# A change to a kernel

A Trainium2 kernel in raw Bass. Each change is traced through the code before it is run; then its result is given, and at the end why.

## The inputs

From the reference program:

~~~python
kernel_name = 'mk_gnn_resnorm_d4_gnn_r64_4beec7'
~~~

The reference program's inputs, by name, type and shape:

~~~text
x: float32 [100000, 64]
src: int32 [50000]
dst: int32 [50000]
edge_attr_32: float32 [50000, 32]
L0_gnn_ws0: float32 [64, 128]
L0_gnn_wn0: float32 [64, 128]
L0_gnn_b0: float32 [128]
L0_gnn_ws1: float32 [128, 128]
L0_gnn_wn1: float32 [128, 128]
L0_gnn_b1: float32 [128]
L0_gnn_ws2: float32 [128, 64]
L0_gnn_wn2: float32 [128, 64]
L0_gnn_b2: float32 [64]
L1_gnn_W1: float32 [64, 64]
L1_gnn_b1: float32 [64]
L1_gnn_W2: float32 [64, 64]
L1_gnn_b2: float32 [64]
L2_gnn_W1: float32 [64, 64]
L2_gnn_b1: float32 [64]
L2_gnn_W2: float32 [64, 64]
L2_gnn_b2: float32 [64]
L3_gnn_mW1: float32 [160, 128]
L3_gnn_mb1: float32 [128]
L3_gnn_mW2: float32 [128, 64]
L3_gnn_mb2: float32 [64]
L3_gnn_uW1: float32 [128, 128]
L3_gnn_ub1: float32 [128]
L3_gnn_uW2: float32 [128, 64]
L3_gnn_ub2: float32 [64]
~~~

## The kernel

This version passes the check below. Parts that the changes do not touch are left out, as marked.

~~~python
import concourse.bass as bass
from concourse import mybir
from contextlib import ExitStack
F32, BF16, I32, U8 = mybir.dt.float32, mybir.dt.bfloat16, mybir.dt.int32, mybir.dt.uint8
ALU = mybir.AluOpType
ACT = mybir.ActivationFunctionType
AX = mybir.AxisListType
P = 128
NT = 16
BN = P * NT
GT = 8
ET = 8
HT = 4
D = 64
H = 128
DE = 32
EPS = 1e-5
# ... lines 18 to 23 stand in the diff
        self.nb = -(-nodes // BN) + 1
        self.nb += self.nb % 2
        self.tiles = self.nb * NT
        self.etiles = self.nb * ET
        assert self.etiles * P >= edges
        self.ix_columns = -(-self.etiles // IX) * IX
        self.rows = self.nb * BN
        assert nodes < self.rows - BN
        self.pad_node = (self.nb - 1) * BN
        self.wide = -(-(self.tiles + NT) // P) * P
def build(nc, z, a, out):
    ctx = ExitStack()
    NB = z.nb
    def sb(name, shape, dt=F32):
        return ctx.enter_context(nc.sbuf_tensor(name, shape, dt))
    def dram(name, shape, dt=F32):
        return nc.dram_tensor(name, shape, dt).ap()
    sets = [[ctx.enter_context(nc.semaphore(f"set{k}_{i}")) for i in range((78, 66)[k])] for k in range(2)]
    names, current = {}, [0]
    soft, base, first = {}, {}, [0]
# ... lines 44 to 46 left out
    def S(name):
        if name in POOL_DMAS:
            key = kept(name)
            if key not in soft:
                soft[key] = ctx.enter_context(nc.semaphore(key))
            return soft[key]
        if name not in names:
            names[name] = sets[current[0]][len(names)]
        return names[name]
# ... lines 56 to 63 left out
    def start_at_one(sp, semaphores):
        for s in semaphores:
            sp.sem_clear(s)
            sp.sem_inc(s, 1)
    def now(uses):
        return uses + (1 + first[0])
    def before(uses):
        return uses + first[0]
    def landed(name, uses, dmas=1):
        return uses * (16 * dmas) + (16 * dmas + since(name))
    s1_t, n1_t = dram("s1_t", [z.rows, H]), dram("n1_t", [z.rows, H])
    s2_t, n2_t = dram("s2_t", [z.rows, D]), dram("n2_t", [z.rows, D])
    x1_t, y1_t, y2_t = (dram(n, [z.rows, D]) for n in ("x1_t", "y1_t", "y2_t"))
# ... lines 77 to 97 stand in the diff
    w0 = sb("w0", [P, H])
    w1 = sb("w1", [P, 2 * H])
    w2 = sb("w2", [P, H])
    wg1, wg2, wi1, wi2 = (sb(n, [P, P]) for n in ("wg1", "wg2", "wi1", "wi2"))
    wm1 = sb("wm1", [P, H])
    wm1e = sb("wm1e", [P, H])
    wm2 = sb("wm2", [P, P])
    wu1, wu2 = sb("wu1", [P, H]), sb("wu2", [P, P])
    b0c, bg1c, bi1c, bm1c, bu1c = (sb(n, [P, 1]) for n in ("b0c", "bg1c", "bi1c", "bm1c", "bu1c"))
    b1r, b2r, bg2r, bi2r, bm2r, bu2r = (
        sb(n, [P, w]) for n, w in (("b1r", H), ("b2r", D), ("bg2r", D), ("bi2r", D), ("bm2r", D), ("bu2r", D)))
    ps_all = ctx.enter_context(nc.psum_tensor("ps_all", [P, 8 * 512], F32))
# ... lines 110 to 117 stand in the diff
    load_b = [work(f"load_b{u}", NT * D * 4) for u in range(2)]
    store_a = [work(f"store_a{u}", NT * H * 4) for u in range(2)]
    store_b = [work(f"store_b{u}", NT * H * 4) for u in range(2)]
# ... lines 121 to 124 left out
    bytes8 = [sb(f"bytes8_{u}", [P, HOT], U8) for u in range(2)]
# ... lines 126 to 128 left out
    def setup():
        pro = ExitStack()
        def tb(name, shape, dt=F32):
            return pro.enter_context(nc.sbuf_tensor(name, shape, dt))
# ... lines 133 to 135 left out
        def part(n, dt=I32):
            v = ring_i[:, used[0]:used[0] + n]
            used[0] += n
            assert used[0] <= RING_H
            return v if dt == I32 else v.bitcast(dt)
        src_i, dst_i, nxt_i = part(E), part(E), part(E)
        t_i, u_i, v_i = part(E), part(E), part(E)
        hi_f, lo_f, gt_f = part(E, F32), part(E, F32), part(E, F32)
# ... lines 144 to 161 stand in the diff
        NW = z.wide // P
        with nc.Block() as block:
            n_loads = [0]
            @block.sync
            def _(sp):
# ... lines 167 to 192 left out
                    load(b[0:D, :], col(n))
                    load(b[D:P, :], col(n))
                for b, n in ((b1r, "L0_gnn_b1"), (b2r, "L0_gnn_b2"), (bg2r, "L1_gnn_b2"), (bi2r, "L2_gnn_b2"),
# ... lines 196 to 220 stand in the diff
                pool.memset(tri[:, :], 1.0).then_inc(S("poolc"), 1)
                pool.wait_ge(S("poolc"), 1)
                pool.affine_select(out=tri[:, :], in_=tri[:, :], compare_op=ALU.is_gt, fill=0.0, base=0,
# ... lines 224 to 226 left out
                pool.affine_select(out=ident[:, :], in_=ident[:, :], compare_op=ALU.not_equal, fill=1.0, base=0,
                                   pattern=[[-1, P]], channel_multiplier=1).then_inc(S("poolc"), 1)
                pool.iota(iota_i[:, :], pattern=[[1, P]], base=0, channel_multiplier=0).then_inc(S("iotas"), 1)
# ... lines 230 to 236 stand in the diff
                        pool.wait_ge(S("winf"), c - 1)
                    for k, ix in enumerate((kw, kw2)):
                        pool.indirect_dma_start(
                            out=win_g[:, c % 2, k, :], out_offset=None, in_=a["dst_rows"],
                            in_offset=bass.IndirectOffsetOnAxis(ap=ix[:, c:c + 1], axis=0)).then_inc(S(f"wing{c % 2}"), 16)
            @block.vector
            def _(ve):
                k = [0]
                def step(ins):
                    k[0] += 1
                    ins.then_inc(S("chain"), 1)
                    ve.wait_ge(S("chain"), k[0])
                V = nc.vector
                for w in (wg1, wg2, wi1, wi2, wm1e, wm2, wu2):
                    last = V.memset(w[:, :], 0.0)
                last.then_inc(S("zeroed"), 1)
# ... lines 253 to 281 left out
                for s in range(steps):
                    if s >= 2:
                        ve.wait_ge(S("hist"), s - 1)
                    for d, v in enumerate((hi_f, lo_f)):
                        V.tensor_tensor(oh[:, s % 2, d, :, :],
                                        i32_f.unsqueeze(1).to_broadcast([P, CH, 32]),
                                        v[:, s * CH:(s + 1) * CH].unsqueeze(2).to_broadcast([P, CH, 32]),
                                        ALU.is_equal).then_inc(S("ohs"), 1)
                ve.wait_ge(S("hist"), steps)
                C, INC, EXC, ENDS, A, B, CC, DD = range(8)
                step(V.tensor_copy(sc[:, C, :], ps[0][0:32, 0:32]))
                step(V.tensor_tensor_scan(sc[:, INC, :], ones[0:32, :], sc[:, C, :], 0.0, ALU.mult, ALU.add))
                V.tensor_copy(sc[:, 10, 0:1], sc[:, INC, 31:32]).then_inc(S("tot"), 1)
                ve.wait_ge(S("rowp"), 1)
                step(V.tensor_copy(sc[:, 10, 1:2], ps[1][0:32, 0:1]))
                step(V.tensor_scalar(sc[:, ENDS, :], sc[:, INC, :], sc[:, 10, 1:2], None, ALU.add))
                step(V.tensor_tensor(sc[:, EXC, :], sc[:, ENDS, :], sc[:, C, :], ALU.subtract))
# ... lines 299 to 306 stand in the diff
                step(V.tensor_scalar(sc[:, CC, :], sc[:, DD, :], float(2 * ET - 2), None, ALU.is_gt))
                step(V.tensor_tensor(sc[:, B, :], sc[:, B, :], sc[:, CC, :], ALU.add))
                step(V.tensor_scalar(sc[:, CC, :], sc[:, DD, :], float(-ET), None, ALU.is_lt))
                step(V.tensor_tensor(sc[:, B, :], sc[:, B, :], sc[:, CC, :], ALU.add))
                step(V.tensor_scalar(sc[:, CC, :], sc[:, 11, :], float(z.tiles - NT), None, ALU.is_lt))
                step(V.tensor_tensor(sc[:, B, :], sc[:, B, :], sc[:, CC, :], ALU.mult))
                step(V.tensor_reduce(viol[0:32, 1:2], sc[:, B, :], AX.X, ALU.add))
                V.tensor_tensor(viol[:, 2:3], viol[:, 0:1], viol[:, 1:2], ALU.add).then_inc(S("viol"), 1)
# ... lines 315 to 336 stand in the diff
                for s in range(steps):
                    pe.wait_ge(S("ohs"), 2 * s + 2)
                    for k in range(CH):
                        last = pe.matmul(ps[0][0:32, 0:32], oh[:, s % 2, 0, k, :], oh[:, s % 2, 1, k, :],
                                         start=(s + k == 0), stop=(s == steps - 1 and k == CH - 1))
                    last.then_inc(S("hist"), 1)
                pe.wait_ge(S("tot"), 1)
                pe.wait_ge(S("poolc"), 4)
                pe.matmul(ps[1][0:32, 0:1], tri[:, :], sc[:, 10, 0:1], start=True, stop=True).then_inc(S("rowp"), 1)
                pe.wait_ge(S("viol"), 1)
                pe.matmul(ps[2][0:1, 0:1], viol[:, 2:3], ones[:, 0:1], start=True, stop=True).then_inc(S("violp"), 1)
                for c in range(NW):
# ... lines 349 to 355 stand in the diff
    g_rows, g_old = work("g_rows", H * 4), work("g_old", H * 4)
    g_new, g_same, g_low = work("g_new", H * 4), work("g_same", P * 4), work("g_low", P * 4)
    g_mask = sb("g_mask", [P, P])
    g_dst = sb("g_dst", [P, P], I32)
# ... lines 360 to 362 left out
    class General:
        def __init__(self, sums, width, table=None, direct=None):
            self.sums, self.width, self.table, self.direct = sums, width, table, direct
        def sync(self, sp):
            W = self.width
            sp.wait_ge(S("g_zero"), now(0))
            with sp.Fori(0, z.nb) as m:
                sp.dma_start(block_of(self.sums, m, W), store_a[0][:, 0:NT * W]).then_inc(S("g_cleared"), 16)
            def tile(m, t):
                k = m * ET + t
                sp.wait_ge(S("g_same"), before(k))
                sp.dma_start(g_dst[:, :], a["dst_rows"][bass.ds(k, 1), :].rearrange("o e -> (o e)").partition_broadcast(P)).then_inc(S("g_dst"), 16)
# ... lines 375 to 381 left out
        def gpsimd(self, pool):
            W = self.width
# ... lines 384 to 406 left out
        def vector(self, ve):
            W = self.width
# ... lines 409 to 415 left out
                def step(ins):
                    c[0] += 1
                    ins.then_inc(S("g_chain"), 1)
                    ve.wait_ge(S("g_chain"), before(k * 6 + c[0]))
# ... lines 420 to 434 left out
        def tensor(self, pe):
            W = self.width
# ... lines 437 to 458 left out
    def bodies(eng, body, by=2, behind=2):
# ... lines 460 to 465 left out
    def exists(m):
        return not isinstance(m, int) or m < NB
# ... lines 468 to 478 left out
    def gather_pool(pool, table, W, pitch, parts):
        def block(m, v, i, c):
            if v % 4 == 0:
                pool.wait_ge(S("ix"), landed("ix", c))
            if not isinstance(m, int) or m >= 2:
                pool.wait_ge(S(f"rows{v % 2}"), landed(f"rows{v % 2}", i - 1, ET))
            n = ET // len(parts)
            for k, summed in enumerate(parts):
# ... lines 487 to 489 left out
                for t in range(k * n, k * n + n):
                    at = v * ET + t
                    pool.indirect_dma_start(
                        out=slot_rows(at, W, pitch), out_offset=None, in_=table,
                        in_offset=bass.IndirectOffsetOnAxis(ap=ix_now[:, at:at + 1], axis=0)).then_inc(S(f"rows{v % 2}"), 16)
        for m in range(min(RB, NB)):
            block(m, m, m // 2, m // 4)
        n = max(NB - RB, 0) // RB
        if n:
            with pool.Fori(1, n + 1) as it:
                for v in range(RB):
# ... lines 501 to 532 stand in the diff
    def tiles3(ap, W=D):
        return ap.rearrange("p (j w) -> p j w", w=W)
    def per_node(table, m, q):
        return table[:, bass.ds(m * NT + q * GT, GT)].unsqueeze(2).to_broadcast([P, GT, D])
    def row(b, W=D, n=GT):
# ... lines 538 to 540 left out
    def norm_center(ve, m, pre, act_groups=()):
        V = nc.vector
        for q in range(2):
            ve.wait_ge(S(f"pre{q}"), now(m))
            V.tensor_reduce(stat[:, q, 0, :], tiles3(pre(q)), AX.X, ALU.add).then_inc(S(f"rs{q}"), 1)
        for q in range(2):
# ... lines 547 to 549 left out
            V.tensor_scalar(stat[:, q, 1, :], stat[:, q, 0, :], -1.0 / D, None, ALU.mult).then_inc(S(f"nm{q}"), 1)
# ... lines 551 to 555 left out
    def norm_square(act, m, q, pre, by_act=False, adds=False):
        A = nc.scalar
        if by_act:
            act.wait_ge(S(f"nm{q}"), now(m))
            for j in range(GT):
                last = A.activation(store_a[1][:, (NT + q * GT + j) * D:(NT + q * GT + j + 1) * D], pre(q)[:, j * D:(j + 1) * D], ACT.Square,
                                    bias=stat[:, q, 1, j:j + 1], accum_out=stat[:, q, 2, j:j + 1])
            last.then_inc(S(f"vs{q}"), 1)
        elif adds:
            act.wait_ge(S(f"xc{q}"), now(m))
            act.wait_ge(S(f"sd{q}"), before(m))
            for j in range(GT):
                last = A.activation(sq[q][:, j * D:(j + 1) * D], tmp[0][q][:, j * D:(j + 1) * D], ACT.Square,
# ... lines 569 to 578 left out
    def norm_apply(act, m, q, pre, to):
        act.wait_ge(S(f"shift{q}"), now(m))
        for j in range(GT):
            last = nc.scalar.activation(group(to, q)[:, j * D:(j + 1) * D], pre(q)[:, j * D:(j + 1) * D], ACT.Identity,
                                        bias=stat[:, q, 5, j:j + 1], scale=stat[:, q, 4, j:j + 1])
        last.then_inc(S(f"out{q}"), 1)
    def norm_var(ve, m, act_groups=()):
# ... lines 586 to 589 left out
    def norm_out(ve, m, to, act_groups=()):
        V = nc.vector
# ... lines 592 to 603 left out
    class Pass:
        ahead = 3
        double = True
        W = D
        pitch = D
# ... lines 609 to 625 left out
        def next_index(self, sp, m, i, v):
            if v % 4 == 2 and exists(m + 6):
                c = m // 4 if isinstance(m, int) else self.chunk
                for k in range(2):
                    name = f"{self.rows_signal}{k}"
                    sp.wait_ge(S(name), landed(name, i, self.rows_dmas))
                sp.wait_ge(S("ix"), landed("ix", c + 1, self.lists))
# ... lines 633 to 635 left out
        def sync_loop(self, sp, windows):
# ... lines 637 to 647 left out
            def next_inputs(m, u):
                if exists(m + 2):
                    for name in self.consumed:
                        sp.wait_ge(S(name), now(m))
# ... lines 652 to 663 stand in the diff
                    self.sync_hot_first(sp, m, i, u)
                for table, buf, W, signals in self.stores:
                    for name in signals:
                        sp.wait_ge(S(name), now(m))
                    sp.dma_start(block_of(table, m, W), buf[u][:, 0:NT * W]).then_inc(S(f"put{u}"), 16)
# ... lines 669 to 687 left out
        def inputs_in(self, eng, i, u):
            eng.wait_ge(S(f"in{u}"), landed(f"in{u}", i, len(self.loads)))
        def stored(self, eng, i, u):
            eng.wait_ge(S(f"put{u}"), before(i * 16 * len(self.stores)))
        def sums_here(self, ve, m, i, u, q, windows):
            if windows:
                ve.wait_ge(S(f"agg{q}"), now(m))
# ... lines 695 to 702 stand in the diff
            return ps[q]
        def bank_free(self, pe, m, q):
            pe.wait_ge(S(f"mean{q}"), before(m))
        def collect(self, pe, m, i, u, q, places):
# ... lines 707 to 710 left out
            pe.wait_ge(S(f"hot{q}"), now(m))
            self.bank_free(pe, m, q)
            sums(pe, range(q * GT, q * GT + GT), lambda j, n: self.bank(u, q)[:, (j % GT) * D:(j % GT + n) * D],
                 D, self.hot_at(u), places).then_inc(S(f"agg{q}"), 1)
        def hot_at(self, u):
            return RING_D + u * HOT if self.double else RING_H
        hot_used = ("agg0", "agg1")
        from_kept = False
        tensor_behind = 2
        def hot(self, ve, m, u, q, windows):
            if windows and exists(m) and not self.from_kept:
# ... lines 722 to 728 stand in the diff
        def load_kept(self, sp, m, u):
            sp.dma_start(bytes8[u][:, :], kept_block(m)).then_inc(S(f"kept{u}"), 16)
        def load_kept_first(self, sp):
            for m in range(4):
                if m >= 2:
                    for q in range(2):
                        sp.wait_ge(S(f"hot{q}"), now(m - 2))
                self.load_kept(sp, m, m % 2)
        def load_kept_next(self, sp, m, u):
            if exists(m + 4):
                for q in range(2):
                    sp.wait_ge(S(f"hot{q}"), now(m + 2))
                self.load_kept(sp, m + 4, u)
        def widen_group(self, act, m, i, u, q, windows):
            if not windows or not exists(m):
                return
            act.wait_ge(S(f"kept{u}"), landed(f"kept{u}", i))
            if not isinstance(m, int) or m >= 2:
                act.wait_ge(S(self.hot_used[q]), before(m - 1))
            nc.scalar.activation(hot_matrices(self.hot_at(u), q), kept_matrices(u, q), ACT.Copy).then_inc(S(f"hot{q}"), 1)
# ... lines 749 to 811 left out
    def pair_transposes(pe, src, bank):
        for r in range(GT // 2):
            last = pe.transpose(bank[:, r * P:(r + 1) * P], src[:, r * P:(r + 1) * P], ident[:, :])
        return last
    def pair_products(pe, lhs, w, bank):
        for r in range(GT // 2):
            last = pe.matmul(bank[:, r * P:(r + 1) * P], lhs[:, r * P:(r + 1) * P], w[:, :], start=True, stop=True)
        return last
    class Sage2(Pass):
# ... lines 821 to 824 left out
            return ps[q + 6 * u]
        def bank_free(self, pe, m, q):
            if not isinstance(m, int) or m >= 2:
# ... lines 828 to 833 stand in the diff
        def load_kept_after(self, sp, back, m, u):
            for q in range(2):
                sp.wait_ge(S(f"hot{q}"), now(m - back))
# ... lines 837 to 842 left out
        def gather_in(self, ve, m, i, u, windows):
# ... lines 844 to 847 left out
            for q in range(2):
                agg = self.sums_here(ve, m, i, u, q, windows)
                ve.wait_ge(S(f"xc{q}"), before(m))
                V.tensor_tensor(tiles3(tmp[1][q][:, :]), tiles3(agg), per_node(invdeg, m, q), ALU.mult).then_inc(S(f"mean{q}"), 1)
# ... lines 852 to 966 left out
        def front(self, pe, m, i, u, windows, places=None):
# ... lines 968 to 984 left out
            self.front(pe, *later(m, i, u), windows, places)
    class Gcn2(Pass):
# ... lines 987 to 992 stand in the diff
            if not isinstance(m, int) or m >= 2:
                pe.wait_ge(S(f"mean{q}"), before(m - 1))
        def pre(self, u):
            return lambda q: (tmp[1], sq)[u][q][:, :]
        def take_block(self, ve, m, i, u, windows):
# ... lines 998 to 1005 left out
            for q in range(2):
                ve.wait_ge(S(f"mean{q}"), now(m))
                ve.wait_ge(S(f"out{q}"), before(m - 1) if exists_before(m) else before(0))
                V.tensor_tensor(tiles3(self.pre(u)(q)), tiles3(tmp[0][q][:, :]), per_node(dis, m, q), ALU.mult).then_inc(S(f"scaled{q}"), 1)
# ... lines 1010 to 1040 left out
                self.collect(pe, *later(m, i, u), 1, self.places(m + 1, 1))
            self.front(pe, *later(m, i, u), windows)
    class Gin(Pass):
# ... lines 1044 to 1049 stand in the diff
            self.inputs_in(ve, i, u)
            agg = self.sums_here(ve, m, i, u, q, windows)
            ve.wait_ge(S(f"tr{q}"), before(m))
            nc.vector.tensor_tensor(load_a[q][:, 0:GT * D], agg, group(load_b[u], q), ALU.add).then_inc(S(f"mean{q}"), 1)
        def vector(self, ve, m, i, u, windows):
# ... lines 1055 to 1057 left out
            for q in range(2):
                ve.wait_ge(S(f"mm{q}"), now(m))
                ve.wait_ge(S(f"out{q}"), before(m))
                V.tensor_tensor(tiles3(tmp[0][q][:, :]), tiles3(ps[6 + q]), row(bi2r), ALU.add).then_inc(S(f"sum{q}"), 1)
            for q in range(2):
                ve.wait_ge(S(f"last{q}"), now(m))
                V.scalar_tensor_tensor(tmp[1][q][:, :], group(load_b[u], q), 2.0, tmp[1][q][:, :], ALU.mult, ALU.add).then_inc(S(f"pre{q}"), 1)
# ... lines 1065 to 1123 left out
    CT = 4
    def tile_transposes(pe, src, bank):
        for r in range(CT):
            last = pe.transpose(bank[:, r * P:(r + 1) * P], src[:, r * P:(r + 1) * P], ident[:, :])
        return last
    def tile_products(pe, lhs, w, bank):
        for r in range(CT):
            last = pe.matmul(bank[:, r * P:(r + 1) * P], lhs[:, r * P:(r + 1) * P], w, start=True, stop=True)
        return last
    class Chunks(Pass):
# ... lines 1134 to 1140 stand in the diff
            if c == 0:
                self.rows_in(pe, i, u)
            if c % 2 == 0:
                pe.wait_ge(S(f"hot{c // 2}"), now(m))
            pe.wait_ge(S(f"mean{c}"), before(m))
            W = self.pitch
            sums(pe, range(c * CT, c * CT + CT), lambda j, n: ps[c][:, (j % CT) * W:(j % CT + n) * W],
                 W, self.hot_at(u), places).then_inc(S(f"agg{c}"), 1)
# ... lines 1149 to 1151 left out
        def tensor_loop(self, pe, windows):
# ... lines 1153 to 1156 left out
            bodies(pe, lambda m, i, u: self.tensor(pe, m, i, u, windows), by=TURN if windows else 2, behind=self.tensor_behind)
    class Sage0(Chunks):
        pitch = D + 1
        ahead = 2
# ... lines 1161 to 1166 stand in the diff
            if not exists(m):
                return
            V = nc.vector
            for c in (2 * q, 2 * q + 1):
                cols = lambda t: t[:, bass.ds(m * NT + c * CT, CT)]
                if windows:
                    ve.wait_ge(S(f"agg{c}"), now(m))
                    agg = tiles3(ps[c][:, 0:CT * (D + 1)], D + 1)
                    V.tensor_scalar(cols(deg).unsqueeze(2), agg[:, :, D:D + 1], 0.0, None, ALU.add).then_inc(S(f"deg{q}"), 1)
                    ve.wait_ge(S(f"deg{q}"), before(m * 2 + (c % 2 + 1)))
                    agg = agg[:, :, 0:D]
                else:
                    ve.wait_ge(S(f"sums{u}"), landed(f"sums{u}", i))
                    agg = tiles3(general_sums(u, D)[:, c * CT * D:(c + 1) * CT * D])
                V.tensor_scalar(stat[:, q, 0, 0:CT], cols(deg), 1.0, None, ALU.max).then_inc(S(f"least{q}"), 1)
                ve.wait_ge(S(f"least{q}"), before(m * 2 + (c % 2 + 1)))
                V.reciprocal(cols(invdeg), stat[:, q, 0, 0:CT]).then_inc(S(f"inv{q}"), 1)
                ve.wait_ge(S(f"inv{q}"), before(m * 2 + (c % 2 + 1)))
                ve.wait_ge(S(f"tr{c}"), before(m))
                V.tensor_tensor(tiles3(load_b[q][:, (c % 2) * CT * P:(c % 2 + 1) * CT * P], P)[:, :, D:P], agg,
                                cols(invdeg).unsqueeze(2).to_broadcast([P, CT, D]), ALU.mult).then_inc(S(f"mean{c}"), 1)
        def vector_loop(self, ve, windows):
# ... lines 1189 to 1195 stand in the diff
            V = nc.vector
            def own(c):
                ve.wait_ge(S(f"nmm{c}"), now(m))
                V.tensor_tensor(tiles3(store_a[u][:, c * 512:(c + 1) * 512], H), tiles3(ps[7], H), row(b1r, H, CT), ALU.add).then_inc(S(f"s1{c}"), 1)
# ... lines 1200 to 1208 left out
        def hot(self, ve, m, u, q, windows):
# ... lines 1210 to 1212 left out
        def narrow(self, act, m, i, u, q):
            act.wait_ge(S(f"hot{q}"), now(m))
            act.wait_ge(S(f"stow{u}"), before(i * 16))
            nc.scalar.activation(kept_matrices(u, q), hot_matrices(self.hot_at(u), q), ACT.Copy).then_inc(S(f"narrow{q}"), 1)
# ... lines 1217 to 1225 left out
        def scalar(self, act, m, i, u, windows):
            A = nc.scalar
# ... lines 1228 to 1294 left out
    class Sage1(Chunks):
        W = H
# ... lines 1297 to 1302 stand in the diff
        def take(self, ve, m, i, u, q, windows):
            if not exists(m):
                return
            self.inputs_in(ve, i, u)
            for c in (2 * q, 2 * q + 1):
# ... lines 1308 to 1310 left out
                else:
                    ve.wait_ge(S(f"sums{u}"), landed(f"sums{u}", i))
                    agg = general_sums(u, H)[:, c * 512:(c + 1) * 512]
                ve.wait_ge(S(f"tr{c}"), before(m))
                for r in range(CT):
                    last = nc.vector.scalar_tensor_tensor(
# ... lines 1317 to 1319 left out
                last.then_inc(S(f"mean{c}"), 1)
# ... lines 1321 to 1329 left out
        def scalar(self, act, m, i, u, windows):
            A = nc.scalar
# ... lines 1332 to 1363 left out
    class Messages(Pass):
        def emit(self):
            other = next_pass(self.number)
            gathered = store_a
            with nc.Block() as block:
# ... lines 1369 to 1402 left out
                def _(pool):
                    def general():
                        def body(m, v, c):
                            if v % 4 == 0:
                                pool.wait_ge(S("ix"), landed("ix", c, 2))
                            for h in range(2):
                                pool.wait_ge(S(f"tr{h}"), before(m))
                                gate(pool)
                                for t in range(HT):
                                    for k, ix in enumerate((ix_now, ix_dst)):
                                        to, at = t * P + k * D, v * ET + h * HT + t
# ... lines 1414 to 1468 left out
    class Update(Pass):
# ... lines 1470 to 1474 left out
        def pairs(self, u, h):
# ... lines 1476 to 1509 left out
        def gpsimd_windows(self, pool):
            def block(m, v, i, c):
# ... lines 1512 to 1519 left out
                for h in range(2):
                    for t in range(HT):
                        for k, ix in enumerate((ix_now, ix_dst)):
                            to, at = t * P + k * D, v * ET + h * HT + t
# ... lines 1524 to 1624 left out
        def turn(self, pe, kind, c, m, i, u, windows):
            n, s = self.use(kind, c, m), c % 2
            if kind == "m":
                pe.wait_ge(S(f"pair{u}"), landed(f"pair{u}", i + 1, 2 * ET))
                source = self.pairs(u, c)
            else:
                pe.wait_ge(S(f"mean{c // 2}"), now(m))
                pe.wait_ge(S(f"own{c // 2}"), now(m))
                source = load_a[c // 2][:, s * 512:(s + 1) * 512]
            self.wait_former(pe, "ev", kind, c, m, windows)
            tile_transposes(pe, source, ps[2 + s]).then_inc(S(f"{kind}tr{s}"), 1)
        def hidden(self, pe, kind, c, m, i, u, windows):
# ... lines 1637 to 1639 left out
            if kind == "m":
                pe.wait_ge(S(f"edges{u}"), landed(f"edges{u}", i + 1))
# ... lines 1642 to 1644 left out
                pe.matmul(ps[4 + s], wu1[:, :], tp[s][:, :], start=True, stop=True).then_inc(S(f"uhid{s}"), 1)
        def products(self, pe, kind, c, m, windows):
            n, s = self.use(kind, c, m), c % 2
# ... lines 1648 to 1661 stand in the diff
                 D, self.hot_at(u), places).then_inc(S(f"agg{q}"), 1)
        def tensor_loop(self, pe, windows):
            if windows:
# ... lines 1665 to 1674 left out
        def tensor(self, pe, m, i, u, windows):
            both = windows and exists(m + 2)
# ... lines 1677 to 1725 left out
                V.tensor_scalar(dis[:, :], above, 2.0, None, ALU.mult).then_inc(S("dis"), 1)
# ... lines 1727 to 1753 left out
                            nc.vector.tensor_scalar(deg[:, bass.ds(m * NT, NT)], tiles3(general_sums(0, D))[:, :, 0], 0.0, None, ALU.add).then_inc(S("deg"), 1)
# ... lines 1755 to 1764 left out
        Sage1(4, n1_t, General(sums2_t, H, table=n1_t)).emit()
        Sage2(5, n2_t, General(sums_t, D, table=n2_t)).emit()
        Gcn1(6, y1_t, General(sums_t, D, table=y1_t)).emit()
        Gcn2(7, y2_t, General(sums_t, D, table=y2_t)).emit()
        Gin(8, x2_t, General(sums_t, D, table=x2_t)).emit()
        Messages(9, x3_t, None).emit()
        Update(10, None, General(sums_t, D, direct=msg_t)).emit()
# ... lines 1772 to 1807 left out
~~~

## The check

Each version is built for the chip and then run in the instruction-level simulator with its race detector on. The run must end, and the outputs must be finite and agree with the reference within bounds. A version can fail by a data race, a semaphore race, a deadlock, NaN or inf, wrong values, a read of memory that it has not written, or a refusal by the build. The simulator fills memory that was never written with NaN and refuses most reads of bytes that still belong to an earlier tile. The race detector takes semaphore waits and drains, with what follows from them, as order. Queue order serves between TensorE's matmuls and transposes, except in the row-tile case below; on another engine it does not order a compute instruction's write after an earlier compute instruction's read, whatever the distance. It also counts as data races, when nothing orders them, two engines on one PSUM bank and 32-partition quadrant, reads included; two matmuls from different row tiles of one tiling mode into one bank and quadrant; and two Pool instructions in which different Q7 cores both read or both write the same 16 partitions, the cores being counted from each operand's start partition. A wait on an engine's compute instruction covers its earlier compute instructions. Most reads of SBUF or PSUM bytes last written under another tensor's name are refused, padding included.

## Change 1, to the kernel above

~~~diff
--- before.py
+++ after.py
@@ -18,6 +18,8 @@
 RB = 8
 RING = RB * ET
 IX = 4 * ET
+SKEWS = 4
+STEP = P // SKEWS
 class Sizes:
     def __init__(self, nodes, edges):
         self.nodes, self.edges = nodes, edges
@@ -77,21 +79,22 @@
     x2_t, x3_t = dram("x2_t", [z.rows, D]), dram("x3_t", [z.rows, D])
     msg_t = dram("msg_t", [z.etiles * P, D])
     sums_t, sums2_t = dram("sums_t", [z.rows, D]), dram("sums2_t", [z.rows, H])
-    hot_d = dram("hot_d", [z.nb * P, 2 * GT * NT * P // GT], U8)
+    hot_d = dram("hot_d", [z.nb * P, NT * P], U8)
     win_d = dram("win_d", [z.wide], I32)
-    slot_d = dram("slot_d", [2, z.wide], I32)
-    pref_d = dram("pref_d", [3, 32 * 32], I32)
+    slot_d = dram("slot_d", [3, z.wide], I32)
+    skew_d = dram("skew_d", [z.wide], I32)
+    pref_d = dram("pref_d", [5, 32 * 32], I32)
     def block_of(table, m, width):
         return table[bass.ds(m * BN, BN), :].rearrange("(p j) f -> p (j f)", p=P)
     src_ix = sb("src_ix", [P, z.ix_columns], I32)
     dst_ix = sb("dst_ix", [P, z.ix_columns], I32)
     dst_f = sb("dst_f", [P, z.etiles])
-    window = sb("window", [P, 2, z.wide])
-    slots = sb("slots", [1, 2, z.tiles], I32)
+    window = sb("window", [P, 3, z.wide])
+    slots = sb("slots", [1, 3, z.tiles], I32)
     flag = sb("flag", [1, 4], I32)
     deg = sb("deg", [P, z.tiles])
     invdeg = sb("invdeg", [P, z.tiles])
-    dis = sb("dis", [P, z.tiles])
+    dis = deg
     ident = sb("ident", [P, P])
     iota = sb("iota", [P, P])
     eps_c = sb("eps_c", [P, 1])
@@ -110,8 +113,8 @@
     ps = [ps_all[:, 512 * i:512 * (i + 1)] for i in range(8)]
     def work(name, bytes_):
         return sb(name, [P, bytes_ // 4])
-    HOT = 2 * 2 * GT * P
-    RING_D, RING_H = RING * (D + 1), RING * H
+    HOT = NT * P
+    RING_D, RING_H = SKEWS * RING * (D + 1), RING * H
     arena = sb("arena", [P, RING_D + 2 * HOT])
     ring = arena[:, 0:RING_H]
     load_a = [work(f"load_a{u}", NT * H * 4) for u in range(2)]
@@ -144,18 +147,21 @@
         i32_i = part(32)
         i32_f = part(32, F32)
         CH = 8
-        oh = tb("oh", [P, 2, 2, CH, 32], BF16)
+        oh = part(2 * CH * 32, BF16).rearrange("p (a b c d) -> p a b c d", a=2, b=2, c=CH)
         tri = tb("tri", [32, 32])
         ones = tb("ones", [P, 32])
-        sc = tb("sc", [32, 12, 32])
-        sc_i = tb("sc_i", [32, 6, 32], I32)
+        sc = part(12 * 32, F32)[0:32, :].rearrange("p (k n) -> p k n", k=12)
+        sc_i = part(8 * 32)[0:32, :].rearrange("p (k n) -> p k n", k=8)
         viol = tb("viol", [P, 4])
         kw = tb("kw", [P, z.wide // P], I32)
         kw2 = tb("kw2", [P, z.wide // P], I32)
         tid = tb("tid", [P, z.wide // P])
-        win_g = tb("win_g", [P, 2, 2, P], I32)
-        win_f = tb("win_f", [P, 2, 2, P])
-        iota_i = tb("iota_i", [P, P], I32)
+        skew = tb("skew", [P, z.wide // P], I32)
+        skew_f = tb("skew_f", [P, z.wide // P])
+        win_g = part(4 * P).rearrange("p (c k e) -> p c k e", c=2, k=2)
+        win_f = part(6 * P, F32).rearrange("p (c k e) -> p c k e", c=2, k=3)
+        upper, apart = part(P, F32), part(P, F32)
+        iota_i = part(P)
         tid_i = tb("tid_i", [P, z.wide // P], I32)
         zero_i = tb("zero_i", [1, 2 * NT], I32)
         steps = E // CH
@@ -196,25 +202,28 @@
                              (bm2r, "L3_gnn_mb2"), (bu2r, "L3_gnn_ub2")):
                     load(b[:, :], a[n].partition_broadcast(P))
                 sp.wait_ge(S("pref"), 1)
+                for k in range(5):
+                    sp.dma_start(pref_d[k, :].rearrange("(a b) -> a b", a=32), sc_i[:, 3 + k, :]).then_inc(S("tabs"), 16)
+                sp.wait_ge(S("tabs"), 80)
+                NR = z.tiles - NT
+                for table, k in ((win_d, 0), (skew_d, 4)):
+                    sp.dma_start(table[NT:z.tiles], pref_d[k, 0:NR]).then_inc(S("tabs2"), 16)
+                    sp.dma_start(table[0:NT].rearrange("(o n) -> o n", o=1), zero_i[:, 0:NT]).then_inc(S("tabs2"), 16)
                 for k in range(3):
-                    sp.dma_start(pref_d[k, :].rearrange("(a b) -> a b", a=32), sc_i[:, 3 + k, :]).then_inc(S("tabs"), 16)
-                sp.wait_ge(S("tabs"), 48)
-                NR = z.tiles - NT
-                sp.dma_start(win_d[NT:z.tiles], pref_d[0, 0:NR]).then_inc(S("tabs2"), 16)
-                sp.dma_start(win_d[0:NT].rearrange("(o n) -> o n", o=1), zero_i[:, 0:NT]).then_inc(S("tabs2"), 16)
-                for k in range(2):
                     sp.dma_start(slot_d[k, NT:z.tiles], pref_d[1 + k, 0:NR]).then_inc(S("tabs2"), 16)
                     sp.dma_start(slot_d[k:k + 1, 0:NT], zero_i[:, 0:NT]).then_inc(S("tabs2"), 16)
                 left = z.wide - z.tiles
                 for at in range(0, left, NT):
                     n = min(NT, left - at)
-                    sp.dma_start(win_d[z.tiles + at:z.tiles + at + n].rearrange("(o n) -> o n", o=1), zero_i[:, 0:n]).then_inc(S("tabs2"), 16)
-                sp.wait_ge(S("tabs2"), 16 * (6 + len(range(0, left, NT))))
-                for k in range(2):
+                    for table in (win_d, skew_d):
+                        sp.dma_start(table[z.tiles + at:z.tiles + at + n].rearrange("(o n) -> o n", o=1), zero_i[:, 0:n]).then_inc(S("tabs2"), 16)
+                sp.wait_ge(S("tabs2"), 16 * (10 + 2 * len(range(0, left, NT))))
+                for k in range(3):
                     sp.dma_start(slots[:, k, :], slot_d[k:k + 1, 0:z.tiles]).then_inc(S("tabs3"), 16)
                 with nc.allow_non_contiguous_dma(reason="a table of a few hundred numbers, once"):
                     sp.dma_start(kw[:, :], win_d.rearrange("(c p) -> p c", p=P)).then_inc(S("tabs4"), 16)
-                sp.wait_ge(S("tabs3"), 32)
+                    sp.dma_start(skew[:, :], skew_d.rearrange("(c p) -> p c", p=P)).then_inc(S("tabs4"), 16)
+                sp.wait_ge(S("tabs3"), 48)
                 sp.wait_ge(S("weights"), 16 * n_loads[0])
             @block.gpsimd
             def _(pool):
@@ -230,7 +239,7 @@
                 pool.iota(i32_i, pattern=[[1, 32]], base=0, channel_multiplier=0).then_inc(S("iotas"), 1)
                 pool.iota(sc_i[:, 0, :], pattern=[[1, 32]], base=0, channel_multiplier=32).then_inc(S("iotas"), 1)
                 pool.iota(tid_i[:, :], pattern=[[P, NW]], base=0, channel_multiplier=1).then_inc(S("iotas"), 1)
-                pool.wait_ge(S("tabs4"), 16)
+                pool.wait_ge(S("tabs4"), 32)
                 pool.wait_ge(S("kw2"), 1)
                 for c in range(NW):
                     if c >= 2:
@@ -299,8 +308,13 @@
                 step(V.tensor_copy(sc_i[:, 1, :], sc[:, EXC, :]))
                 step(V.tensor_scalar(sc_i[:, 3, :], sc_i[:, 1, :], 7, None, ALU.logical_shift_right))
                 step(V.tensor_copy(sc[:, A, :], sc_i[:, 3, :]))
-                step(V.tensor_scalar(sc[:, B, :], sc[:, A, :], float(P), float(2 * P), ALU.mult, ALU.add))
+                step(V.tensor_scalar(sc_i[:, 2, :], sc_i[:, 1, :], 5, None, ALU.logical_shift_right))
+                step(V.tensor_copy(sc[:, 8, :], sc_i[:, 2, :]))
+                step(V.tensor_scalar(sc[:, B, :], sc[:, 8, :], float(STEP), float(P), ALU.mult, ALU.add))
                 step(V.tensor_tensor(sc[:, B, :], sc[:, ENDS, :], sc[:, B, :], ALU.is_gt))
+                step(V.tensor_scalar(sc_i[:, 2, :], sc_i[:, 2, :], SKEWS - 1, None, ALU.bitwise_and))
+                step(V.tensor_scalar(sc_i[:, 7, :], sc_i[:, 2, :], 5, None, ALU.logical_shift_left))
+                step(V.tensor_scalar(sc_i[:, 6, :], sc_i[:, 2, :], 6, None, ALU.logical_shift_left))
                 step(V.tensor_scalar(sc_i[:, 1, :], sc_i[:, 0, :], 4, 3, ALU.logical_shift_right, ALU.logical_shift_left))
                 step(V.tensor_copy(sc[:, CC, :], sc_i[:, 1, :]))
                 step(V.tensor_tensor(sc[:, DD, :], sc[:, A, :], sc[:, CC, :], ALU.subtract))
@@ -315,22 +329,28 @@
                 step(V.tensor_scalar(sc_i[:, 1, :], sc_i[:, 3, :], 1.0, None, ALU.add))
                 step(V.tensor_scalar(sc_i[:, 4, :], sc_i[:, 3, :], RING - 1, None, ALU.bitwise_and))
                 step(V.tensor_scalar(sc_i[:, 5, :], sc_i[:, 1, :], RING - 1, None, ALU.bitwise_and))
+                step(V.tensor_tensor(sc_i[:, 6, :], sc_i[:, 6, :], sc_i[:, 4, :], ALU.add))
                 step(V.tensor_scalar(sc[:, A, :], sc[:, A, :], float(z.etiles - 1), None, ALU.min))
                 V.tensor_copy(sc_i[:, 3, :], sc[:, A, :]).then_inc(S("pref"), 1)
                 ve.wait_ge(S("violp"), 1)
                 step(V.tensor_scalar(sc[0:1, CC, 0:1], ps[2][0:1, 0:1], 1.0, None, ALU.min))
                 step(V.tensor_copy(flag[0:1, 0:1], sc[0:1, CC, 0:1]))
-                ve.wait_ge(S("tabs4"), 16)
+                ve.wait_ge(S("tabs4"), 32)
                 V.tensor_scalar(kw2[:, :], kw[:, :], 1.0, None, ALU.add).then_inc(S("kw2"), 1)
+                step(V.tensor_copy(skew_f[:, :], skew[:, :]))
                 for c in range(NW):
                     ve.wait_ge(S(f"wing{c % 2}"), 32 * (c // 2 + 1))
                     if c >= 2:
                         ve.wait_ge(S("wint"), c - 1)
-                    V.tensor_scalar(win_f[:, c % 2, :, :], win_g[:, c % 2, :, :], tid[:, c:c + 1], None,
-                                    ALU.add).then_inc(S("winf"), 1)
+                    step(V.tensor_scalar(win_f[:, c % 2, 0:2, :], win_g[:, c % 2, :, :], tid[:, c:c + 1], None, ALU.add))
+                    step(V.tensor_scalar(upper, iota[:, :], skew_f[:, c:c + 1], None, ALU.is_ge))
+                    step(V.tensor_tensor(apart, win_f[:, c % 2, 0, :], win_f[:, c % 2, 1, :], ALU.subtract))
+                    step(V.tensor_tensor(apart, apart, upper, ALU.mult))
+                    step(V.tensor_tensor(win_f[:, c % 2, 2, :], apart, win_f[:, c % 2, 1, :], ALU.add))
+                    ve.sem_inc(S("winf"), 1)
                     ve.wait_ge(S("wint"), c + 1)
                     V.tensor_copy(window[:, :, c * P:(c + 1) * P],
-                                  ps[4 + c % 2][:, 0:2 * P].rearrange("p (k t) -> p k t", k=2)).then_inc(S("wins"), 1)
+                                  ps[4 + c % 2][:, 0:3 * P].rearrange("p (k t) -> p k t", k=3)).then_inc(S("wins"), 1)
                 ve.wait_ge(S("wins"), NW)
             @block.tensor
             def _(pe):
@@ -349,7 +369,7 @@
                     pe.wait_ge(S("winf"), c + 1)
                     if c >= 2:
                         pe.wait_ge(S("wins"), c - 1)
-                    for k in range(2):
+                    for k in range(3):
                         last = pe.transpose(ps[4 + c % 2][:, k * P:(k + 1) * P], win_f[:, c % 2, k, :], ident[:, :])
                     last.then_inc(S("wint"), 1)
         pro.close()
@@ -501,32 +521,43 @@
                     block(it * RB + v, v, it * (RB // 2) + v // 2, it * 2 + v // 4)
         for m in range((n + 1) * RB, NB):
             block(m, m % RB, m // 2, m // 4)
-    def hot_matrices(at, q):
-        return arena[:, at:at + HOT].rearrange("p (q k j n) -> p q k j n", q=2, k=2, j=GT)[:, q]
-    def one_hots(ve, m, q, at):
+    def hot_matrices(at, q, pairs=False):
+        if pairs:
+            return arena[:, at:at + 2 * HOT].rearrange("p (q k j n) -> p q k j n", q=2, k=2, j=GT)[:, q]
+        return arena[:, at:at + HOT].rearrange("p (q j n) -> p q j n", q=2, j=GT)[:, q]
+    def one_hots(ve, m, q, at, pairs=False):
         V = nc.vector
-        V.tensor_tensor(hot_matrices(at, q),
-                        iota[:, :].unsqueeze(1).unsqueeze(1).to_broadcast([P, 2, GT, P]),
-                        window[:, :, bass.ds(m * NT + q * GT, GT)].unsqueeze(3).to_broadcast([P, 2, GT, P]),
-                        ALU.is_equal).then_inc(S(f"hot{q}"), 1)
+        if pairs:
+            V.tensor_tensor(hot_matrices(at, q, True),
+                            iota[:, :].unsqueeze(1).unsqueeze(1).to_broadcast([P, 2, GT, P]),
+                            window[:, 0:2, bass.ds(m * NT + q * GT, GT)].unsqueeze(3).to_broadcast([P, 2, GT, P]),
+                            ALU.is_equal).then_inc(S(f"hot{q}"), 1)
+        else:
+            V.tensor_tensor(hot_matrices(at, q),
+                            iota[:, :].unsqueeze(1).to_broadcast([P, GT, P]),
+                            window[:, 2, bass.ds(m * NT + q * GT, GT)].unsqueeze(2).to_broadcast([P, GT, P]),
+                            ALU.is_equal).then_inc(S(f"hot{q}"), 1)
     def kept_matrices(u, q):
-        return bytes8[u][:, :].rearrange("p (q k j n) -> p q k j n", q=2, k=2, j=GT)[:, q]
+        return bytes8[u][:, :].rearrange("p (q j n) -> p q j n", q=2, j=GT)[:, q]
     def kept_block(m):
         return hot_d[bass.ds(m * P, P), :]
-    def places_of(m, tiles):
+    def places_of(m, tiles, pairs=False):
         return [nc.values_load_multi_w_load_instructions(
-            slots[0:1, k, bass.ds(m * NT + tiles[0], len(tiles))], engines=(mybir.EngineType.PE,), min_val=0, max_val=RING - 1,
-            skip_runtime_bounds_check_because="the table holds remainders by RING")[1] for k in range(2)]
+            slots[0:1, k, bass.ds(m * NT + tiles[0], len(tiles))], engines=(mybir.EngineType.PE,), min_val=0,
+            max_val=(RING if pairs else SKEWS * RING) - 1,
+            skip_runtime_bounds_check_because="the table holds remainders by RING, and which of the skewed rings")[1]
+            for k in ((0, 1) if pairs else (2,))]
     def sums(pe, tiles, out, W, at, places):
-        first = tiles[0]
+        first, n = tiles[0], len(places)
         def both(ap):
             return ap.rearrange("p (o w) -> p o w", o=1).to_broadcast([P, 2, W])
         for j in tiles:
-            for k in range(2):
-                rows = ring[:, bass.ds(places[k][j - first] * W, W)]
+            for k in range(n):
+                rows = arena[:, bass.ds(places[k][j - first] * W, W)]
                 wide = W == D and j % GT < GT - 1
-                last = pe.matmul(out(j, 2) if wide else out(j, 1), hot_matrices(at, j // GT)[:, k, j % GT, :],
-                                 both(rows) if wide else rows, start=(k == 0), stop=(k == 1))
+                hot = hot_matrices(at, j // GT, True)[:, k, j % GT, :] if n == 2 else hot_matrices(at, j // GT)[:, j % GT, :]
+                last = pe.matmul(out(j, 2) if wide else out(j, 1), hot,
+                                 both(rows) if wide else rows, start=(k == 0), stop=(k == n - 1))
         return last
     def group(ap, q, W=D):
         return ap[:, q * GT * W:(q + 1) * GT * W]
@@ -652,12 +683,20 @@
                     self.load_block(sp, m + 2, u)
                     if not windows:
                         self.load_sums(sp, m + 2, u)
+            if windows:
+                for m in range(2):
+                    self.skewed(sp, m, m // 2, m % 2)
             for m in range(self.inputs_ahead):
                 next_inputs(m, m % 2)
             if windows and self.from_kept:
                 self.load_kept_last(sp)
+            if windows:
+                for m in range(2, self.skew_lead):
+                    self.skewed(sp, m, m // 2, m % 2)
             def body(m, i, u, v):
                 if windows:
+                    to = (u + self.skew_lead) % 2
+                    self.skewed(sp, m + self.skew_lead, i + (u + self.skew_lead - to) // 2, to)
                     self.sync_rows(sp, m, i, u, v)
                 next_inputs(m + self.inputs_ahead, (u + self.inputs_ahead) % 2)
                 if windows:
@@ -695,8 +734,29 @@
                 return self.bank(u, q)[:, 0:GT * D]
             ve.wait_ge(S(f"sums{u}"), landed(f"sums{u}", i))
             return group(general_sums(u, D), q)
+        two_windows = False
+        skew_lead = 2
+        SKEW_DMAS = 3 * (SKEWS - 1)
         def rows_in(self, pe, i, u):
-            pe.wait_ge(S(f"rows{u}"), landed(f"rows{u}", i, ET))
+            pe.wait_ge(S(f"skew{u}"), landed(f"skew{u}", i, self.SKEW_DMAS))
+        def rows_landed(self, sp, m, i, u):
+            sp.wait_ge(S(f"rows{u}"), landed(f"rows{u}", i, ET))
+        def skewed(self, sp, m, i, u):
+            if self.two_windows or not exists(m):
+                return
+            self.rows_landed(sp, m, i, u)
+            sp.sem_inc(S("copying"), 1)
+            if not isinstance(m, int) or m >= 2:
+                sp.wait_ge(S("agg0"), before(m - 1))
+            sp.sem_inc(S("copying"), 1)
+            W, at = self.pitch, (m % RB) * ET
+            last = (at + (RING - 1)) % RING
+            def ring_of(k, slot, n):
+                return bass.ds((slot + k * RING) * W, n * W)
+            for k in range(1, SKEWS):
+                low = k * STEP
+                for a, b, to, source, n in ((low, P, at, at, ET), (0, low, at, at + 1, ET - 1), (0, low, last, at, 1)):
+                    sp.dma_start(arena[a:b, ring_of(k, to, n)], arena[a:b, ring_of(0, source, n)]).then_inc(S(f"skew{u}"), 16)
         def places(self, m, q):
             return places_of(m, range(q * GT, q * GT + GT)) if exists(m) else None
         def bank(self, u, q):
@@ -722,7 +782,7 @@
                 back = 2 if self.double else 1
                 if not isinstance(m, int) or m >= back:
                     ve.wait_ge(S(self.hot_used[q]), before(m + (1 - back)))
-                one_hots(ve, m, q, self.hot_at(u))
+                one_hots(ve, m, q, self.hot_at(u), self.two_windows)
         def hots(self, ve, m, u, windows):
             for q in range(2):
                 self.hot(ve, m, u, q, windows)
@@ -828,6 +888,7 @@
                 pe.wait_ge(S(f"mean{q}"), before(m - 1))
         inputs_ahead = 1
         tensor_behind = 4
+        skew_lead = 4
         from_kept = True
         def load_kept_last(self, sp):
             self.load_kept_after(sp, 2, 4, 0)
@@ -987,6 +1048,7 @@
         loads = ((y2_t, load_a, D), (x1_t, load_b, D))
         stores = ((x2_t, store_a, D, ("out0", "out1")),)
         consumed = ("mean0", "mean1", "sum0", "sum1")
+        skew_lead = 3
         def bank(self, u, q):
             return ps[q + 6 * u]
         def bank_free(self, pe, m, q):
@@ -1044,6 +1106,7 @@
         loads = ((x2_t, load_b, D),)
         stores = ((x3_t, store_a, D, ("out0", "out1")),)
         consumed = ("pre0", "pre1")
+        skew_lead = 3
         def take(self, ve, m, i, u, q, windows):
             if not exists(m):
                 return
@@ -1134,7 +1197,7 @@
         parts = ("agg0", "agg1", "agg2", "agg3")
         hot_used = ("agg1", "agg3")
         def places(self, m, c):
-            return places_of(m, range(c * CT, c * CT + CT)) if exists(m) else None
+            return places_of(m, range(c * CT, c * CT + CT), self.two_windows) if exists(m) else None
         def collect_chunk(self, pe, m, i, u, c, places):
             if not exists(m):
                 return
@@ -1161,6 +1224,10 @@
         loads = (None,)
         stores = ((s1_t, store_a, H, ("s13",)), (n1_t, store_b, H, ("n13",)))
         consumed = ("hid3",)
+        def rows_landed(self, sp, m, i, u):
+            if isinstance(m, int) and m == 0:
+                sp.wait_ge(S("zeros"), before(3))
+            super().rows_landed(sp, m, i, u)
         def load_block(self, sp, m, u):
             sp.dma_start(load_a[u][0:D, :], a["x_cols"][:, bass.ds(m * BN, BN)]).then_inc(S(f"in{u}"), 16)
         def take(self, ve, m, i, u, q, windows):
@@ -1189,7 +1256,7 @@
             for q in range(2):
                 nc.vector.memset(load_b[q][:, :], 0.0).then_inc(S("zeros"), 1)
             if windows:
-                nc.vector.memset(tiles3(ring[:, 0:RING * (D + 1)], D + 1)[:, :, D:D + 1], 1.0).then_inc(S("zeros"), 1)
+                nc.vector.memset(tiles3(arena[:, 0:RING_D], D + 1)[:, :, D:D + 1], 1.0).then_inc(S("zeros"), 1)
             ve.wait_ge(S("zeros"), before(3 if windows else 2))
             super().vector_loop(ve, windows)
         def vector(self, ve, m, i, u, windows):
@@ -1297,6 +1364,9 @@
         pitch = H
         ahead = 2
         double = False
+        two_windows = True
+        def rows_in(self, pe, i, u):
+            pe.wait_ge(S(f"rows{u}"), landed(f"rows{u}", i, ET))
         loads = ((s1_t, load_a, H),)
         stores = ((s2_t, store_a, D, ("s23",)), (n2_t, store_b, D, ("n23",)))
         consumed = ("mean3",)
@@ -1648,14 +1718,14 @@
             pe.wait_ge(S(f"{kind}rel{s}"), now(n))
             self.wait_former(pe, "sum", kind, c, m, windows)
             tile_products(pe, tq[s], (wm2 if kind == "m" else wu2)[:, :], ps[6 + s]).then_inc(S(f"{kind}mm{s}"), 1)
-        def rows_in(self, pe, m):
+        def rows_landed(self, sp, m, i, u):
             for h in range(2):
-                pe.wait_ge(S(f"msum{h}"), now(m))
+                sp.wait_ge(S(f"msum{h}"), now(m))
         def collect(self, pe, m, i, u, q, places):
             if not exists(m):
                 return
             if q == 0:
-                self.rows_in(pe, m)
+                self.rows_in(pe, i, u)
             pe.wait_ge(S(f"hot{q}"), now(m))
             pe.wait_ge(S(f"mean{q}"), before(m))
             sums(pe, range(q * GT, q * GT + GT), lambda j, n: ps[q][:, (j % GT) * D:(j % GT + n) * D],
~~~

### Trace

1. Hunks in order.
- Constants: `SKEWS = 4`, `STEP = 32`.
- Tables: `hot_d` halves, `slot_d` gets 3 rows, `pref_d` 5, new `skew_d`, `window` and `slots` get 3 planes, `dis = deg`.
- Arena: `HOT` 4096 to 2048 columns, `RING_D` 4160 to 16640.
- Setup scratch moves into parts of the ring; new `skew`, `skew_f`, `upper`, `apart`, `win_f` with 3 planes.
- Table DMAs on `tabs`, `tabs2`, `tabs3`, `tabs4`; Pool waits 32.
- Prefix arithmetic for `sc_i` rows 2, 6, 7; window selection on Vector; three transposes.
- `hot_matrices`, `one_hots`, `places_of`, `sums` get one-window and pair forms.
- `sync_loop` issues `skewed`; `rows_in` waits `skew{u}`; `skew_lead` is set per pass.
- Sage0 waits `zeros`; Sage1 keeps two windows; Update renames `rows_in` to `rows_landed`.

2. Setup parts. `oh` needs 2·2·8·32 = 1024 bf16, which is `part(512)`. `sc` takes 384, `sc_i` 256, `win_g` 512, `win_f` 768, `upper` and `apart` 256, `iota_i` 128. The total is 2816 beside 64 and nine `E`, against 8192. `E` is unprinted, and the assertion guards it. All are views of the ring, hence of `arena`, so no other tensor name enters.

3. Table counts. `tabs` has 5·16 = 80, as waited. `tabs2` has two tables with two DMAs each (4), three slot rows with two each (6), and two per left-over chunk, matching `10 + 2 * len(...)`. `tabs3` has 48. `tabs4` has 32, and both Vector and Pool wait 32, so `skew` has landed before `step(V.tensor_copy(skew_f[:, :], skew[:, :]))`. These close.

4. Prefix arithmetic. Take EXC = 1000. `>> 7` gives A = 7; `>> 5` gives 31; the limit is 31·32 + 128 = 1120, with the window starting at 992. `31 & 3` = 3; row 7 is 96 and row 6 is 192 + 7 = 199. Ring 3, slot 7 should hold edges 7·128 + 96 = 992 onward, which agrees. `sc_i[:, 1, :]` is read by both shifts before it is overwritten, and `sc_i[:, 3, :]` is clamped only after row 4. Each new op is inside `step`; the final op raises `pref` behind them.

5. Window selection. `upper` is 1 for e ≥ skew, so plane 2 is plane 0 there and plane 1 below: upper partitions from tile A, lower from A+1. Does the bare `ve.sem_inc(S("winf"), 1)` fire early? The PSUM page of the Trainium skill warns that a sequencer increment does not signal completion. Here the preceding `step` has waited on `chain` for the last write, so the data exists. For c = 2, `wint >= 1` orders reuse of `win_f`. Pool's `winf >= c - 1` covers the `win_g` reads. Three transposes use 384 of 512 columns.

6. Skewed copies at m = 1: `at` = 8, `last` = 7. For k = 1, partitions 32..127 copy slots 8..15 straight; partitions 0..31 copy 9..15 to 8..14, and slot 8 to 7. So ring 1 slot 7 holds tile 7's upper part and tile 8's lower part, as step 5 demands. At m = 0, `last` is 63. At m = 8, `at` is 0 again. Nine DMAs per block equal `SKEW_DMAS = 3 * (SKEWS - 1)`.

7. Could a matmul read a slot before its lower part arrives? The violation test keeps A relative to the node block within -8..14. The table is shifted by NT, so step m handles node block m-1, and A runs from 8(m-2) to 8m+6. Slot 8m+7, whose lower part needs block m+1, is never read at m. Block 0's tiles use place 0 in ring 0. No NaN arises here.

8. Overwriting. Copy m writes the slots of the earlier lap, blocks m-8 and the last of m-9, last read by step m-6. `sp.wait_ge(S("agg0"), before(m - 1))` proves step m-2's agg0, and TensorE queue order covers older steps. Steps m-2 and m-1, which may still run, read up to 8m-2, not 8m-1. The copy's source is overwritten by gather m+8; PE has waited for the copy before agg of block m. Pool's exact gate is left out.

9. Could increments of `skew{u}` from two blocks meet one wait? Block m+2 issues only after agg0 of m, and PE waits `skew{u}` before that. Each full count therefore precedes the next group, as the DMA page's one-semaphore warning requires. `copying` is never waited on.

10. Index parity: lead 3 at m = 1, u = 1, i = 0 gives to = 0 and i = 2, block 4, right. Lead 4 keeps u and adds 2. `exists(m + lead)` is true for loop expressions; the loop already calls `exists(m + 6)` in `next_index`, so a peeled tail suited to that covers 4. The printed lines leave out that loop's bound.

11. Sage0 ones. The memset covers 16640/65 = 256 rows, all four rings. The copies read column 64 of ring 0, so they need it first: `sp.wait_ge(S("zeros"), before(3))` at m = 0 closes this for all later blocks, and Sync follows program order.

12. `sums` with n = 1: each matmul has `start` and `stop` true. A wide one also writes the next tile's columns, which the next matmul overwrites. `first_mm` clears bits, not data, and no group remains open. With n = 2, `two_windows` supplies places, hot matrices and window planes 0:2 alike in Sage1. Its hot region is 8192 + 4096 = 12288, inside 20736. Kept bytes are 2048 per partition in Sage0's `narrow`, in `hot_d` and in `widen_group`.

13. Deadlock. Body m waits agg0 of m+lead-2 before its own stores. In Gcn2, PE collects group 0 of m+1 in the `front` before tensor(m), and lead 3 waits agg0 of m+1; the blocks' inputs and earlier copies were issued before. Sage2's lead 4 waits agg0 of m+2: copy m+2 was issued in body m-2, and its loads run one block further ahead through `inputs_ahead = 1`. The prologue issues copies 0 and 1 before `load_kept_last`, which needs hot 2, hence agg of block 0. No cycle shows, though Sage2's `front` is left out.

14. Update: `skewed(m + 2)` waits `msum` of m+2, and tensor(m) handles those messages, waiting `landed(f"edges{u}", i + 1)`. Whether those edges load before body m's `sync_rows` is left out. PE collects through `self.rows_in(pe, i, u)`, now the base method, so the order msum, copy, collect is complete.

15. `dis = deg`. `V.tensor_scalar(dis[:, :], above, 2.0, ...)` overwrites degrees; the printed later users are the `per_node(dis, ...)` reads. Whether its hidden computation rereads `deg` is not shown. The arena grows to 82944 bytes from 49408, `bytes8` loses 4096; the total cannot be formed. Three new semaphore names in each pass that issues skewed copies draw on sets of 78 and 66, whose use is unprinted. The skill does not refuse a register-held SBUF offset on a DMA; these starts are 4-byte aligned.

16. Weighing. No fault is established. The riskiest new access is the skewed copy into a slot adjoining live ones; the agg0 wait and the `2 * ET - 2` bound close it. Remaining doubt lies in Update's edge loading, Sage2's lead, the `dis` alias and the semaphore count. The forecast is a pass.

Verdict before the run: it passes the check (chance of passing: 72 in 100).

### Result

The version passed the check. It also gave the right result on a Trainium2 chip.

## Why change 1 passed

A near version failed with a semaphore race:

~~~text
SemaphoreRace: SP (I-2265) increments semaphore 116:set0_16 from 145 to 161 and is not ordered after PE (I-5297)'s wait for it >= 145, which can be met by SP (I-2206) (incremented it to 17), SP (I-2207) (incremented it to 33), SP (I-2208) (incremented it to 49), SP (I-2209) (incremented it to 65), SP (I-2210) (incremented it to 81), SP (I-2211) (incremented it to 97), SP (I-2212) (incremented it to 113), SP (I-2213) (incremented it to 129), SP (I-2214) (incremented it to 145) and also by SP (I-2207) (incremented it to 33), SP (I-2208) (incremented it to 49), SP (I-2209) (incremented it to 65), SP (I-2210) (incremented it to 81), SP (I-2211) (incremented it to 97), SP (I-2212) (incremented it [cut]
~~~

From that version to this one:

~~~diff
--- before.py
+++ after.py
@@ -684,9 +684,9 @@
                     if not windows:
                         self.load_sums(sp, m + 2, u)
+            if windows:
+                for m in range(2):
+                    self.skewed(sp, m, m // 2, m % 2)
             for m in range(self.inputs_ahead):
                 next_inputs(m, m % 2)
-            if windows:
-                for m in range(2):
-                    self.skewed(sp, m, m // 2, m % 2)
             if windows and self.from_kept:
                 self.load_kept_last(sp)
@@ -746,4 +746,8 @@
                 return
             self.rows_landed(sp, m, i, u)
+            sp.sem_inc(S("copying"), 1)
+            if not isinstance(m, int) or m >= 2:
+                sp.wait_ge(S("agg0"), before(m - 1))
+            sp.sem_inc(S("copying"), 1)
             W, at = self.pitch, (m % RB) * ET
             last = (at + (RING - 1)) % RING
~~~

The riskiest place is the shared semaphore `skew{u}`. Blocks m and m+2 both use it, and each block adds nine increments of 16. PE waits on it through `pe.wait_ge(S(f"skew{u}"), landed(f"skew{u}", i, self.SKEW_DMAS))`, which is 1 + 9·16 = 145 for the first block of a parity.

The near version's message fits this. I-2206 to I-2214 are nine SP increments, from 17 to 145. I-2265 takes the count to 161 without being ordered after PE's wait or after all nine of those increments, so that wait could be met by a mixture of two blocks' copies. The semaphore is printed as `set0_16`; that it is a `skew` semaphore, and I-2265 block 2's first copy, is likely from the count.

The difference that closes it is `sp.wait_ge(S("agg0"), before(m - 1))` for m of 2 and above. Its value equals `now(m - 2)`, which PE's sums of block m-2 raise. Those sums follow PE's `skew{u}` wait, so the next nine increments come after it. In the passes that gather, `rows_landed` shows the gathered rows, not that wait.

The rule comes from the message. The DMA skill page gives the same hazard for two DMAs in flight that share one semaphore.

The trace in hindsight. The forecast was right. Step 9 decided it: block m+2's copies follow agg0 of block m, and PE's `skew{u}` wait precedes that agg0. Step 8 cites the same line for overwriting; step 6's nine DMAs per block match the message's nine increments. Steps 8, 13, 14 and 15 rested partly on left-out lines: Pool's gate, Sage2's `front`, Update's edge loading, later uses of `deg`, and the semaphore and space totals. The pass settles those doubts for the checked run, and the chip run also gave the right result.

To carry over. When a change adds DMA copies that share a completion semaphore between alternate blocks, check that the issuing queue waits for something the consumer raises after its own wait on that semaphore, or for the earlier group's full count, before the next group's first increment. A wait for the copies' source data alone gives neither order, unless that data's producer had itself waited for such a signal or count.
